# A change to a kernel

A Trainium2 kernel in Tile for eight cores. Each change is traced through the code before it is run; then its result is given, and at the end why.

## The kernel

This version passes the check below.

~~~python
import concourse.bass as bass
from concourse import mybir
F32 = mybir.dt.float32
BF16 = mybir.dt.bfloat16
F16 = mybir.dt.float16
ACT = mybir.ActivationFunctionType
ALU = mybir.AluOpType
AX = mybir.AxisListType
NT = 3
L = 750
S = 375
D = 256
NE = 8
EPS = 1e-5
LAST = S - 2 * 128
def input_shard_spec():
    return {"x": (("core_a", "core_b", "hbm"), None, None)}
def kernel(tc, ins, outs):
    nc = tc.nc
    pe, dve, act, pool, sp = nc.tensor, nc.vector, nc.scalar, nc.gpsimd, nc.sync
    out = outs[0]
    with (
        tc.tile_pool(name="const", bufs=1) as const,
        tc.tile_pool(name="wk", bufs=2) as wk,
        tc.tile_pool(name="att", bufs=3) as att,
        tc.tile_pool(name="psS", bufs=2, space=bass.MemoryType.PSUM) as psS,
        tc.tile_pool(name="psT", bufs=2, space=bass.MemoryType.PSUM) as psT,
        tc.tile_pool(name="psM", bufs=2, space=bass.MemoryType.PSUM) as psM,
    ):
        def ct(shape, dt, name):
            return const.tile(shape, dt, name=name)
        x_sb = ct([128, NT, 512], BF16, "x_sb")
        dve.memset(x_sb[:, 2, :], 0.0)
        xv = ins["x"].rearrange("a (t k) c -> (a t) (k c)", k=2)
        sp.dma_start(out=x_sb[:, 0, :], in_=xv[0:128])
        cw_sb = ct([128, 2, 512], BF16, "cw_sb")
        act.dma_start(out=cw_sb[:], in_=ins["L0_tok_conv_w"].rearrange("(h p) i k -> p h (i k)", p=128))
        sp.dma_start(out=x_sb[:, 1, :], in_=xv[128:256])
        sp.dma_start(out=x_sb[0:LAST, 2, :], in_=xv[256:S])
        gam = ct([128, D], BF16, "gam")
        bet = ct([128, D], BF16, "bet")
        cb = ct([128, D], BF16, "cb")
        pool.dma_start(out=cb[:], in_=ins["L0_tok_conv_b"][:].partition_broadcast(128))
        pool.dma_start(out=gam[:], in_=ins["L0_tok_ln_gamma"][:].partition_broadcast(128))
        pool.dma_start(out=bet[:], in_=ins["L0_tok_ln_beta"][:].partition_broadcast(128))
        wq_sb = ct([128, 8, D], BF16, "wq_sb")
        wqv = ins["L0_attn_Wq"].rearrange("(x u j d) c -> u x d j c", x=2, u=2, j=4, d=64)
        for u in range(2):
            for xx in range(2):
                act.dma_start(out=wq_sb[u * 64:(u + 1) * 64, xx * 4:(xx + 1) * 4, :], in_=wqv[u, xx])
        wk_sb = ct([128, 2, D], BF16, "wk_sb")
        act.dma_start(out=wk_sb[:], in_=ins["L0_attn_Wk"].rearrange("(h p) c -> p h c", p=128))
        wv_sb = ct([128, 2, D], BF16, "wv_sb")
        act.dma_start(out=wv_sb[:], in_=ins["L0_attn_Wv"].rearrange("(h p) c -> p h c", p=128))
        wo_sb = ct([128, 2, 1024], BF16, "wo_sb")
        sp.dma_start(out=wo_sb[:], in_=ins["L0_attn_Wo"].rearrange("(h p) c -> p h c", p=128))
        wg1 = ct([128, 2, 64], BF16, "wg1")
        sp.dma_start(out=wg1[:], in_=ins["L0_ffn_wg1"].rearrange("(k p) g -> p k g", p=128))
        bg1b = ct([64, 1], BF16, "bg1b")
        sp.dma_start(out=bg1b[:], in_=ins["L0_ffn_bg1"].rearrange("(g o) -> g o", o=1))
        wg2b = ct([64, NE], BF16, "wg2b")
        sp.dma_start(out=wg2b[:], in_=ins["L0_ffn_wg2"][:, :])
        win = ct([128, NE, 2, 512], BF16, "win")
        wout = ct([128, NE, 4, D], BF16, "wout")
        for e in range(NE):
            sp.dma_start(out=win[:, e], in_=ins["L0_ffn_w_in"][e].rearrange("(k p) f -> p k f", p=128))
            sp.dma_start(out=wout[:, e], in_=ins["L0_ffn_w_out"][e].rearrange("(f p) d -> p f d", p=128))
        idb = ct([128, 128], BF16, "idb")
        idh = ct([128, 128], F16, "idh")
        cmask = ct([128, 128], F16, "cmask")
        emask = ct([128, 128], F16, "emask")
        for t in (idb, idh):
            dve.memset(t[:], 0.0)
            pool.affine_select(out=t[:], in_=t[:], compare_op=ALU.not_equal, fill=1.0, base=0,
                               pattern=[[-1, 128]], channel_multiplier=1)
        dve.memset(cmask[:], 0.0)
        pool.affine_select(out=cmask[:], in_=cmask[:], compare_op=ALU.is_ge, fill=-100.0, base=0,
                           pattern=[[-1, 128]], channel_multiplier=1)
        dve.memset(emask[:], 0.0)
        pool.affine_select(out=emask[:], in_=emask[:], compare_op=ALU.is_gt, fill=-100.0, base=0,
                           pattern=[[1, 128]], channel_multiplier=-1)
        nhalf = ct([128, 1], F32, "nhalf")
        dve.memset(nhalf[:], -0.5)
        econ = ct([128, NE], F32, "econ")
        dve.memset(econ[:], 2.718281828459045)
        bg1 = ct([64, 1], F32, "bg1")
        pool.tensor_copy(out=bg1[:], in_=bg1b[:])
        wg2 = ct([64, NE], F32, "wg2")
        pool.tensor_copy(out=wg2[:], in_=wg2b[:])
        def transposes(blocks, dst, copy):
            pt = psT.tile([128, 8, 128], BF16, name="pt")
            for k, b in enumerate(blocks):
                pe.transpose(pt[:, k, :], b, idb[:])
            copy(out=dst, in_=pt[:, 0:len(blocks), :])
        cwT = ct([128, 4, D], BF16, "cwT")
        cwv = cw_sb[:].rearrange("p h (i k) -> p h k i", k=2)
        transposes([cwv[:, h, j // 2, (j % 2) * 128:(j % 2 + 1) * 128] for j in range(4) for h in range(2)],
                   cwT[:].rearrange("p j (h o) -> p (j h) o", h=2), dve.tensor_copy)
        xT = ct([128, 4, NT, 128], BF16, "xT")
        xs = ct([128, NT, D], F32, "xs")
        h_sb = ct([128, NT, D], F32, "h_sb")
        xnT = ct([128, 2, NT, 128], BF16, "xnT")
        def rstd_of(mv, name):
            ve = wk.tile([128, 1], F32, name=name + "v")
            pool.tensor_scalar(out=ve[:], in0=mv[:, 1:2], scalar1=EPS, scalar2=None, op0=ALU.add)
            r = wk.tile([128, 1], F32, name=name + "r")
            pool.tensor_tensor(out=r[:], in0=ve[:], in1=nhalf[:], op=ALU.pow)
            return r
        def norm(src, dst, name):
            st = wk.tile([128, 6], F32, name=name + "st")
            dve.bn_stats(out=st[:], in_=src)
            mv = wk.tile([128, 2], F32, name=name + "mv")
            dve.bn_aggr(out=mv[:], in_=st[:])
            r = rstd_of(mv, name)
            dve.tensor_scalar(out=dst, in0=src, scalar1=mv[:, 0:1], scalar2=r[:], op0=ALU.subtract, op1=ALU.mult)
        for i in range(NT):
            transposes([x_sb[:, i, j * 128:(j + 1) * 128] for j in range(4)], xT[:, :, i, :], act.copy)
            pool.tensor_tensor(out=xs[:, i, :], in0=x_sb[:, i, 0:256], in1=x_sb[:, i, 256:512], op=ALU.add)
            dve.scalar_tensor_tensor(out=xs[:, i, :], in0=xs[:, i, :], scalar=0.5, in1=cb[:], op0=ALU.mult, op1=ALU.add)
            ps = psM.tile([128, 512], F32, name="m")
            for j in range(4):
                pe.matmul(ps[:, 0:D], lhsT=xT[:, j, i, :], rhs=cwT[:, j, :], start=(j == 0), stop=(j == 3))
            y = wk.tile([128, D], F32, name="y")
            dve.tensor_tensor(out=y[:], in0=ps[:, 0:D], in1=xs[:, i, :], op=ALU.add)
            yn = wk.tile([128, D], F32, name="yn")
            norm(y[:], yn[:], "n0")
            dve.tensor_tensor(out=yn[:], in0=yn[:], in1=gam[:], op=ALU.mult)
            dve.tensor_tensor(out=h_sb[:, i, :], in0=yn[:], in1=bet[:], op=ALU.add)
            xn = wk.tile([128, D], BF16, name="xn")
            norm(h_sb[:, i, :], xn[:], "n1")
            transposes([xn[:, 0:128], xn[:, 128:256]], xnT[:, :, i, :], act.copy)
        wqT = ct([128, 2, 8, 128], BF16, "wqT")
        for kc in range(2):
            transposes([wq_sb[:, m, kc * 128:(kc + 1) * 128] for m in range(8)], wqT[:, kc], dve.tensor_copy)
        wkvT = ct([128, 2, 512], BF16, "wkvT")
        transposes([w[:, hh, kc * 128:(kc + 1) * 128] for kc in range(2) for w in (wk_sb, wv_sb) for hh in range(2)],
                   wkvT[:].rearrange("p k (m c) -> p (k m) c", m=4), dve.tensor_copy)
        woT = ct([128, 8, D], BF16, "woT")
        for ch in range(2):
            transposes([wo_sb[:, ch, m * 128:(m + 1) * 128] for m in range(8)],
                       woT[:, :, ch * 128:(ch + 1) * 128], dve.tensor_copy)
        QT = ct([128, 8, NT, 128], BF16, "QT")
        KT = ct([128, 2, NT, 128], BF16, "KT")
        V = ct([128, NT, 4, 65], BF16, "V")
        dve.memset(V[:], 1.0)
        xa = xnT[:].rearrange("p k t n -> p k (t n)")
        for xx in range(2):
            ps = psM.tile([128, 512], F32, name="m")
            for kc in range(2):
                pe.matmul(ps[:, 0:384], lhsT=wkvT[:, kc, xx * 128:(xx + 1) * 128], rhs=xa[:, kc, :], start=(kc == 0), stop=(kc == 1))
            dve.tensor_copy(out=KT[:, xx].rearrange("p t n -> p (t n)"), in_=ps[:, 0:384])
        for i in range(NT):
            ps = psM.tile([128, 512], F32, name="m")
            for kc in range(2):
                pe.matmul(ps[:, 0:D], lhsT=xnT[:, kc, i, :], rhs=wkvT[:, kc, 256:512], start=(kc == 0), stop=(kc == 1))
            dve.tensor_copy(out=V[:, i, :, 0:64], in_=ps[:, 0:D].rearrange("p (g d) -> p g d", g=4))
        for m in range(8):
            ps = psM.tile([128, 512], F32, name="m")
            for kc in range(2):
                pe.matmul(ps[:, 0:384], lhsT=wqT[:, kc, m, :], rhs=xa[:, kc, :], start=(kc == 0), stop=(kc == 1))
            (act.copy if m % 2 else dve.tensor_copy)(out=QT[:, m].rearrange("p t n -> p (t n)"), in_=ps[:, 0:384])
        SC = 1.0 / 8.0 / 30.0
        O_sb = [ct([128, 16, 64], BF16, "O%d" % i) for i in range(NT)]
        def attention(i):
            K = (i + 1) * 128
            nj = 4 >> i
            if i == 2:
                nj = 1
            nh = 2 * nj
            KA = KT[:].rearrange("p x t n -> p x (t n)")
            for xx in range(2):
                for j0 in range(0, 4, nj):
                    s = psS.tile([128, 2, 512], F32, name="s")
                    for jj in range(nj):
                        for u in range(2):
                            pe.matmul(s[:, u, jj * K:(jj + 1) * K],
                                      lhsT=QT[u * 64:(u + 1) * 64, xx * 4 + j0 + jj, i, :],
                                      rhs=KA[u * 64:(u + 1) * 64, xx, 0:K], start=True, stop=True)
                    t = att.tile([128, nh, K], F16, name="t%d" % i)
                    tu = t[:].rearrange("p (u j) k -> p u (j k)", u=2)
                    act.activation(out=tu, in_=s[:, :, 0:nj * K], func=ACT.Tanh, scale=SC)
                    pool.tensor_tensor(out=t[:, :, K - 128:K], in0=t[:, :, K - 128:K],
                                       in1=cmask[:].unsqueeze(1).to_broadcast([128, nh, 128]), op=ALU.add)
                    if i == 2:
                        pool.tensor_tensor(out=t[:, :, 0:128], in0=t[:, :, 0:128],
                                           in1=emask[:].unsqueeze(1).to_broadcast([128, nh, 128]), op=ALU.add)
                    f1 = att.tile([128, nh, K // 2], F16, name="f1%d" % i)
                    dve.tensor_tensor(out=f1[:], in0=t[:, :, 0:K // 2], in1=t[:, :, K // 2:K], op=ALU.max)
                    f2 = att.tile([128, nh, K // 4], F16, name="f2%d" % i)
                    dve.tensor_tensor(out=f2[:], in0=f1[:, :, 0:K // 4], in1=f1[:, :, K // 4:K // 2], op=ALU.max)
                    mx = att.tile([128, nh], F32, name="mx%d" % i)
                    dve.tensor_reduce(out=mx[:], in_=f2[:], axis=AX.X, op=ALU.max)
                    nm = att.tile([128, nh], F32, name="nm%d" % i)
                    dve.tensor_scalar(out=nm[:], in0=mx[:], scalar1=-30.0, scalar2=None, op0=ALU.mult)
                    p = att.tile([128, nh, K], F16, name="p%d" % i)
                    for hh in range(nh):
                        act.activation(out=p[:, hh, :], in_=t[:, hh, :], func=ACT.Exp, scale=30.0, bias=nm[:, hh:hh + 1])
                    nb = i + 1
                    pt = psT.tile([128, 8, 128], F16, name="pt")
                    for hh in range(nh):
                        for b in range(nb):
                            pe.transpose(pt[:, hh * nb + b, :], p[:, hh, b * 128:(b + 1) * 128], idh[:])
                    pT = att.tile([128, 8, 128], F16, name="pT")
                    dve.tensor_copy(out=pT[:, 0:nh * nb, :], in_=pt[:, 0:nh * nb, :])
                    for u in range(2):
                        o = psM.tile([128, 512], F32, name="m")
                        ov = o[:, 0:nj * 65].rearrange("p (j d) -> p j d", j=nj)
                        for jj in range(nj):
                            hh = u * nj + jj
                            for b in range(nb):
                                pe.matmul(ov[:, jj, :], lhsT=pT[:, hh * nb + b, :], rhs=V[:, b, 2 * xx + u, :],
                                          start=(b == 0), stop=(b == nb - 1))
                        rc = att.tile([128, nj, 1], F32, name="rc%d" % i)
                        dve.reciprocal(out=rc[:], in_=ov[:, :, 64:65])
                        h0 = 4 * (2 * xx + u) + j0
                        dve.tensor_tensor(out=O_sb[i][:, h0:h0 + nj, :], in0=ov[:, :, 0:64],
                                          in1=rc[:].to_broadcast([128, nj, 64]), op=ALU.mult)
        h2 = ct([128, NT, D], F32, "h2")
        x2T = ct([128, NT, 2, 128], BF16, "x2T")
        gates = ct([128, NT, NE], F32, "gates")
        def project(i):
            of = O_sb[i][:].rearrange("p h d -> p (h d)")
            oT = wk.tile([128, 8, 128], BF16, name="oT")
            transposes([of[:, m * 128:(m + 1) * 128] for m in range(8)], oT[:], dve.tensor_copy)
            ps = psM.tile([128, 512], F32, name="m")
            for m in range(8):
                pe.matmul(ps[:, 0:D], lhsT=oT[:, m, :], rhs=woT[:, m, :], start=(m == 0), stop=(m == 7))
            dve.tensor_tensor(out=h2[:, i, :], in0=ps[:, 0:D], in1=h_sb[:, i, :], op=ALU.add)
            xn2 = wk.tile([128, D], BF16, name="xn2")
            norm(h2[:, i, :], xn2[:], "n2")
            transposes([xn2[:, 0:128], xn2[:, 128:256]], x2T[:, i], dve.tensor_copy)
        def route(i):
            ps = psM.tile([128, 512], F32, name="m")
            for kc in range(2):
                pe.matmul(ps[0:64, 0:128], lhsT=wg1[:, kc, :], rhs=x2T[:, i, kc, :], start=(kc == 0), stop=(kc == 1))
            gT = wk.tile([64, 128], F32, name="gT")
            act.activation(out=gT[:], in_=ps[0:64, 0:128], func=ACT.Gelu, bias=bg1[:], scale=1.0)
            lp = psM.tile([128, 512], F32, name="m")
            pe.matmul(lp[:, 0:NE], lhsT=gT[:], rhs=wg2[:], start=True, stop=True)
            lg = wk.tile([128, NE], F32, name="lg")
            dve.tensor_copy(out=lg[:], in_=lp[:, 0:NE])
            mx = wk.tile([128, 8], F32, name="mx8")
            dve.max(out=mx[:], in_=lg[:])
            dl = wk.tile([128, NE], F32, name="dl")
            dve.tensor_scalar(out=dl[:], in0=lg[:], scalar1=mx[:, 0:1], scalar2=None, op0=ALU.subtract)
            ex = wk.tile([128, NE], F32, name="ex")
            pool.tensor_tensor(out=ex[:], in0=econ[:], in1=dl[:], op=ALU.pow)
            sm = wk.tile([128, 1], F32, name="sm")
            dve.tensor_reduce(out=sm[:], in_=ex[:], axis=AX.X, op=ALU.add)
            rs = wk.tile([128, 1], F32, name="rs")
            dve.reciprocal(out=rs[:], in_=sm[:])
            sel = wk.tile([128, NE], F32, name="sel")
            dve.tensor_scalar(out=sel[:], in0=lg[:], scalar1=mx[:, 1:2], scalar2=rs[:], op0=ALU.is_ge, op1=ALU.mult)
            dve.tensor_tensor(out=gates[:, i, :], in0=ex[:], in1=sel[:], op=ALU.mult)
        ob = [ct([128, D], BF16, "ob%d" % i) for i in range(NT)]
        def moe(i):
            acc = h2[:, i, :]
            for e0 in range(0, NE, 2):
                hp = psS.tile([128, 2, 512], F32, name="s")
                for ee in range(2):
                    for f in range(4):
                        for kc in range(2):
                            pe.matmul(hp[:, ee, f * 128:(f + 1) * 128], lhsT=win[:, e0 + ee, kc, f * 128:(f + 1) * 128],
                                      rhs=x2T[:, i, kc, :], start=(kc == 0), stop=(kc == 1))
                hT = att.tile([128, 2, 4, 128], BF16, name="hT")
                act.activation(out=hT[:].rearrange("p e f n -> p e (f n)"), in_=hp[:], func=ACT.Gelu)
                op = psM.tile([128, 512], F32, name="m")
                for ee in range(2):
                    for f in range(4):
                        pe.matmul(op[:, ee * D:(ee + 1) * D], lhsT=hT[:, ee, f, :], rhs=wout[:, e0 + ee, f, :],
                                  start=(f == 0), stop=(f == 3))
                for ee in range(2):
                    e = e0 + ee
                    if e == NE - 1:
                        dst = ob[i][:]
                    else:
                        nacc = wk.tile([128, D], F32, name="acc")
                        dst = nacc[:]
                    dve.scalar_tensor_tensor(out=dst, in0=op[:, ee * D:(ee + 1) * D], scalar=gates[:, i, e:e + 1],
                                             in1=acc, op0=ALU.mult, op1=ALU.add)
                    acc = dst
        ev = [ct([128, 8, D], BF16, "ev%d" % i) for i in range(NT)]
        for i in range(NT):
            attention(i)
            project(i)
        with tc.collective(replica_groups=[list(range(8))], shared_outs=[e[:] for e in ev], sems=NT) as cc:
            for i in range(NT):
                route(i)
                moe(i)
                inc = cc.remote_dma_broadcast_einops(ev[i][:], ob[i][:], remote_sem=cc.sems[i], repeat="R p f -> S p R f")
                cc.wait_inc(cc.sems[i], inc, acquire=[ev[i][:]])
                n = 128 if i < 2 else LAST
                sp.dma_start(out=out[:, i * 128:i * 128 + n, :].rearrange("r p f -> p r f"), in_=ev[i][0:n])
~~~

## The check

Each version is built for the chip and then run in the instruction-level simulator with its race detector on. The run must end, and the outputs must be finite and agree with the reference within bounds. A version can fail by a data race, a semaphore race, a deadlock, NaN or inf, wrong values, a read of memory that it has not written, or a refusal by the build. The simulator fills memory that was never written with NaN and refuses most reads of bytes that still belong to an earlier tile. Tile gives a tile its slot at its first write; tiles of one tag take their slots in the order in which the code first writes them, while other ready work may be reordered; a deadlock over slots is found when the kernel is built.

## Change 1, to the kernel above

~~~diff
--- before.py
+++ after.py
@@ -21,203 +21,224 @@
     out = outs[0]
     with (
         tc.tile_pool(name="const", bufs=1) as const,
-        tc.tile_pool(name="wk", bufs=2) as wk,
-        tc.tile_pool(name="att", bufs=3) as att,
+        tc.tile_pool(name="wk", bufs=3) as wk,
+        tc.tile_pool(name="att", bufs=4) as att,
         tc.tile_pool(name="psS", bufs=2, space=bass.MemoryType.PSUM) as psS,
         tc.tile_pool(name="psT", bufs=2, space=bass.MemoryType.PSUM) as psT,
         tc.tile_pool(name="psM", bufs=2, space=bass.MemoryType.PSUM) as psM,
     ):
         def ct(shape, dt, name):
             return const.tile(shape, dt, name=name)
+        idb = ct([128, 128], BF16, "idb")
+        idl = ct([128, 128], BF16, "idl")
+        idh = ct([128, 128], F16, "idh")
+        for t, v in ((idb, 1.0), (idl, 0.5), (idh, 1.0)):
+            dve.memset(t[:], 0.0)
+            pool.affine_select(out=t[:], in_=t[:], compare_op=ALU.not_equal, fill=v, base=0,
+                               pattern=[[-1, 128]], channel_multiplier=1)
         x_sb = ct([128, NT, 512], BF16, "x_sb")
+        cw_sb = ct([128, 2, 512], BF16, "cw_sb")
+        cb0 = ct([128, D], BF16, "cb0")
+        on0 = ct([128, 128], BF16, "on0")
         dve.memset(x_sb[:, 2, :], 0.0)
-        xv = ins["x"].rearrange("a (t k) c -> (a t) (k c)", k=2)
-        sp.dma_start(out=x_sb[:, 0, :], in_=xv[0:128])
-        cw_sb = ct([128, 2, 512], BF16, "cw_sb")
-        act.dma_start(out=cw_sb[:], in_=ins["L0_tok_conv_w"].rearrange("(h p) i k -> p h (i k)", p=128))
-        sp.dma_start(out=x_sb[:, 1, :], in_=xv[128:256])
-        sp.dma_start(out=x_sb[0:LAST, 2, :], in_=xv[256:S])
-        gam = ct([128, D], BF16, "gam")
-        bet = ct([128, D], BF16, "bet")
-        cb = ct([128, D], BF16, "cb")
-        pool.dma_start(out=cb[:], in_=ins["L0_tok_conv_b"][:].partition_broadcast(128))
-        pool.dma_start(out=gam[:], in_=ins["L0_tok_ln_gamma"][:].partition_broadcast(128))
-        pool.dma_start(out=bet[:], in_=ins["L0_tok_ln_beta"][:].partition_broadcast(128))
-        wq_sb = ct([128, 8, D], BF16, "wq_sb")
-        wqv = ins["L0_attn_Wq"].rearrange("(x u j d) c -> u x d j c", x=2, u=2, j=4, d=64)
-        for u in range(2):
-            for xx in range(2):
-                act.dma_start(out=wq_sb[u * 64:(u + 1) * 64, xx * 4:(xx + 1) * 4, :], in_=wqv[u, xx])
-        wk_sb = ct([128, 2, D], BF16, "wk_sb")
-        act.dma_start(out=wk_sb[:], in_=ins["L0_attn_Wk"].rearrange("(h p) c -> p h c", p=128))
-        wv_sb = ct([128, 2, D], BF16, "wv_sb")
-        act.dma_start(out=wv_sb[:], in_=ins["L0_attn_Wv"].rearrange("(h p) c -> p h c", p=128))
-        wo_sb = ct([128, 2, 1024], BF16, "wo_sb")
-        sp.dma_start(out=wo_sb[:], in_=ins["L0_attn_Wo"].rearrange("(h p) c -> p h c", p=128))
-        wg1 = ct([128, 2, 64], BF16, "wg1")
-        sp.dma_start(out=wg1[:], in_=ins["L0_ffn_wg1"].rearrange("(k p) g -> p k g", p=128))
-        bg1b = ct([64, 1], BF16, "bg1b")
-        sp.dma_start(out=bg1b[:], in_=ins["L0_ffn_bg1"].rearrange("(g o) -> g o", o=1))
-        wg2b = ct([64, NE], BF16, "wg2b")
-        sp.dma_start(out=wg2b[:], in_=ins["L0_ffn_wg2"][:, :])
-        win = ct([128, NE, 2, 512], BF16, "win")
-        wout = ct([128, NE, 4, D], BF16, "wout")
-        for e in range(NE):
-            sp.dma_start(out=win[:, e], in_=ins["L0_ffn_w_in"][e].rearrange("(k p) f -> p k f", p=128))
-            sp.dma_start(out=wout[:, e], in_=ins["L0_ffn_w_out"][e].rearrange("(f p) d -> p f d", p=128))
-        idb = ct([128, 128], BF16, "idb")
-        idh = ct([128, 128], F16, "idh")
-        cmask = ct([128, 128], F16, "cmask")
-        emask = ct([128, 128], F16, "emask")
-        for t in (idb, idh):
-            dve.memset(t[:], 0.0)
-            pool.affine_select(out=t[:], in_=t[:], compare_op=ALU.not_equal, fill=1.0, base=0,
-                               pattern=[[-1, 128]], channel_multiplier=1)
-        dve.memset(cmask[:], 0.0)
-        pool.affine_select(out=cmask[:], in_=cmask[:], compare_op=ALU.is_ge, fill=-100.0, base=0,
-                           pattern=[[-1, 128]], channel_multiplier=1)
-        dve.memset(emask[:], 0.0)
-        pool.affine_select(out=emask[:], in_=emask[:], compare_op=ALU.is_gt, fill=-100.0, base=0,
-                           pattern=[[1, 128]], channel_multiplier=-1)
+        dve.memset(cb0[:], 0.0)
+        dve.memset(on0[:], 1.0)
         nhalf = ct([128, 1], F32, "nhalf")
         dve.memset(nhalf[:], -0.5)
         econ = ct([128, NE], F32, "econ")
         dve.memset(econ[:], 2.718281828459045)
+        xv = ins["x"].rearrange("a (t k) c -> (a t) (k c)", k=2)
+        gam = ct([128, D], BF16, "gam")
+        bet = ct([128, D], BF16, "bet")
+        wq_sb = ct([128, 8, D], BF16, "wq_sb")
+        wk_sb = ct([128, 2, D], BF16, "wk_sb")
+        wv_sb = ct([128, 2, D], BF16, "wv_sb")
+        wo_sb = ct([128, 2, 1024], BF16, "wo_sb")
+        wg1 = ct([128, 2, 64], BF16, "wg1")
+        bg1b = ct([64, 1], BF16, "bg1b")
+        wg2b = ct([64, NE], BF16, "wg2b")
+        win = ct([128, NE, 2, 512], BF16, "win")
+        wout = ct([128, NE, 4, D], BF16, "wout")
+        sp.dma_start(out=x_sb[:, 0, :], in_=xv[0:128])
+        act.dma_start(out=cw_sb[:], in_=ins["L0_tok_conv_w"].rearrange("(h p) i k -> p h (i k)", p=128))
+        sp.dma_start(out=x_sb[:, 1, :], in_=xv[128:256])
+        sp.dma_start(out=x_sb[0:LAST, 2, :], in_=xv[256:S])
+        act.dma_start(out=cb0[0:1, :], in_=ins["L0_tok_conv_b"].rearrange("(a c) -> a c", a=1))
+        sp.dma_start(out=wq_sb[:], in_=ins["L0_attn_Wq"].rearrange("(m p) c -> p m c", p=128))
+        sp.dma_start(out=gam[:], in_=ins["L0_tok_ln_gamma"][:].partition_broadcast(128))
+        sp.dma_start(out=bet[:], in_=ins["L0_tok_ln_beta"][:].partition_broadcast(128))
+        sp.dma_start(out=wk_sb[:], in_=ins["L0_attn_Wk"].rearrange("(h p) c -> p h c", p=128))
+        sp.dma_start(out=wv_sb[:], in_=ins["L0_attn_Wv"].rearrange("(h p) c -> p h c", p=128))
+        sp.dma_start(out=wo_sb[:], in_=ins["L0_attn_Wo"].rearrange("(h p) c -> p h c", p=128))
+        sp.dma_start(out=wg1[:], in_=ins["L0_ffn_wg1"].rearrange("(k p) g -> p k g", p=128))
+        sp.dma_start(out=bg1b[:], in_=ins["L0_ffn_bg1"].rearrange("(g o) -> g o", o=1))
+        sp.dma_start(out=wg2b[:], in_=ins["L0_ffn_wg2"][:, :])
+        for e in range(0, NE, 2):
+            for ee in range(2):
+                sp.dma_start(out=win[:, e + ee], in_=ins["L0_ffn_w_in"][e + ee].rearrange("(k p) f -> p k f", p=128))
+            for ee in range(2):
+                sp.dma_start(out=wout[:, e + ee], in_=ins["L0_ffn_w_out"][e + ee].rearrange("(f p) d -> p f d", p=128))
         bg1 = ct([64, 1], F32, "bg1")
-        pool.tensor_copy(out=bg1[:], in_=bg1b[:])
         wg2 = ct([64, NE], F32, "wg2")
-        pool.tensor_copy(out=wg2[:], in_=wg2b[:])
-        def transposes(blocks, dst, copy):
+        def transposes(blocks, dst, copy, dt=BF16, ident=None):
             pt = psT.tile([128, 8, 128], BF16, name="pt")
             for k, b in enumerate(blocks):
                 pe.transpose(pt[:, k, :], b, idb[:])
             copy(out=dst, in_=pt[:, 0:len(blocks), :])
         cwT = ct([128, 4, D], BF16, "cwT")
         cwv = cw_sb[:].rearrange("p h (i k) -> p h k i", k=2)
+        xT = ct([128, NT, 4, 128], BF16, "xT")
+        h_sb = ct([128, NT, D], F32, "h_sb")
+        xnT = ct([128, NT, 2, 128], BF16, "xnT")
+        def xpose_x(i, copy):
+            transposes([x_sb[:, i, j * 128:(j + 1) * 128] for j in range(4)], xT[:, i], copy)
+        xpose_x(0, dve.tensor_copy)
         transposes([cwv[:, h, j // 2, (j % 2) * 128:(j % 2 + 1) * 128] for j in range(4) for h in range(2)],
                    cwT[:].rearrange("p j (h o) -> p (j h) o", h=2), dve.tensor_copy)
-        xT = ct([128, 4, NT, 128], BF16, "xT")
-        xs = ct([128, NT, D], F32, "xs")
-        h_sb = ct([128, NT, D], F32, "h_sb")
-        xnT = ct([128, 2, NT, 128], BF16, "xnT")
-        def rstd_of(mv, name):
+        xpose_x(1, act.copy)
+        xpose_x(2, act.copy)
+        def stats(src, name):
+            st = wk.tile([128, 6], F32, name=name + "st")
+            dve.bn_stats(out=st[:], in_=src)
+            mv = wk.tile([128, 2], F32, name=name + "mv")
+            dve.bn_aggr(out=mv[:], in_=st[:])
             ve = wk.tile([128, 1], F32, name=name + "v")
             pool.tensor_scalar(out=ve[:], in0=mv[:, 1:2], scalar1=EPS, scalar2=None, op0=ALU.add)
             r = wk.tile([128, 1], F32, name=name + "r")
             pool.tensor_tensor(out=r[:], in0=ve[:], in1=nhalf[:], op=ALU.pow)
-            return r
-        def norm(src, dst, name):
-            st = wk.tile([128, 6], F32, name=name + "st")
-            dve.bn_stats(out=st[:], in_=src)
-            mv = wk.tile([128, 2], F32, name=name + "mv")
-            dve.bn_aggr(out=mv[:], in_=st[:])
-            r = rstd_of(mv, name)
-            dve.tensor_scalar(out=dst, in0=src, scalar1=mv[:, 0:1], scalar2=r[:], op0=ALU.subtract, op1=ALU.mult)
-        for i in range(NT):
-            transposes([x_sb[:, i, j * 128:(j + 1) * 128] for j in range(4)], xT[:, :, i, :], act.copy)
-            pool.tensor_tensor(out=xs[:, i, :], in0=x_sb[:, i, 0:256], in1=x_sb[:, i, 256:512], op=ALU.add)
-            dve.scalar_tensor_tensor(out=xs[:, i, :], in0=xs[:, i, :], scalar=0.5, in1=cb[:], op0=ALU.mult, op1=ALU.add)
+            return mv, r
+        def conv(i):
             ps = psM.tile([128, 512], F32, name="m")
             for j in range(4):
-                pe.matmul(ps[:, 0:D], lhsT=xT[:, j, i, :], rhs=cwT[:, j, :], start=(j == 0), stop=(j == 3))
-            y = wk.tile([128, D], F32, name="y")
-            dve.tensor_tensor(out=y[:], in0=ps[:, 0:D], in1=xs[:, i, :], op=ALU.add)
-            yn = wk.tile([128, D], F32, name="yn")
-            norm(y[:], yn[:], "n0")
-            dve.tensor_tensor(out=yn[:], in0=yn[:], in1=gam[:], op=ALU.mult)
-            dve.tensor_tensor(out=h_sb[:, i, :], in0=yn[:], in1=bet[:], op=ALU.add)
-            xn = wk.tile([128, D], BF16, name="xn")
-            norm(h_sb[:, i, :], xn[:], "n1")
-            transposes([xn[:, 0:128], xn[:, 128:256]], xnT[:, :, i, :], act.copy)
-        wqT = ct([128, 2, 8, 128], BF16, "wqT")
-        for kc in range(2):
-            transposes([wq_sb[:, m, kc * 128:(kc + 1) * 128] for m in range(8)], wqT[:, kc], dve.tensor_copy)
-        wkvT = ct([128, 2, 512], BF16, "wkvT")
-        transposes([w[:, hh, kc * 128:(kc + 1) * 128] for kc in range(2) for w in (wk_sb, wv_sb) for hh in range(2)],
-                   wkvT[:].rearrange("p k (m c) -> p (k m) c", m=4), dve.tensor_copy)
-        woT = ct([128, 8, D], BF16, "woT")
-        for ch in range(2):
-            transposes([wo_sb[:, ch, m * 128:(m + 1) * 128] for m in range(8)],
-                       woT[:, :, ch * 128:(ch + 1) * 128], dve.tensor_copy)
-        QT = ct([128, 8, NT, 128], BF16, "QT")
+                pe.matmul(ps[:, 0:D], lhsT=xT[:, i, j, :], rhs=cwT[:, j, :], start=(j == 0), stop=False)
+            pe.matmul(ps[:, 0:D], lhsT=on0[:], rhs=cb0[:], start=False, stop=False)
+            for j in range(4):
+                pe.matmul(ps[:, (j % 2) * 128:(j % 2 + 1) * 128], lhsT=xT[:, i, j, :], rhs=idl[:], start=False, stop=(j == 3))
+            return ps
+        def ln_front(i, ps):
+            mv, r = stats(ps[:, 0:D], "n0")
+            a = wk.tile([128, D], F32, name="a")
+            dve.scalar_tensor_tensor(out=a[:], in0=ps[:, 0:D], scalar=mv[:, 0:1], in1=gam[:], op0=ALU.subtract, op1=ALU.mult)
+            dve.scalar_tensor_tensor(out=h_sb[:, i, :], in0=a[:], scalar=r[:], in1=bet[:], op0=ALU.mult, op1=ALU.add)
+        def ln_apply(src, name, dst):
+            mv, r = stats(src, name)
+            dve.tensor_scalar(out=dst, in0=src, scalar1=mv[:, 0:1], scalar2=r[:], op0=ALU.subtract, op1=ALU.mult)
+        QT = ct([128, NT, 8, 128], BF16, "QT")
         KT = ct([128, 2, NT, 128], BF16, "KT")
         V = ct([128, NT, 4, 65], BF16, "V")
-        dve.memset(V[:], 1.0)
-        xa = xnT[:].rearrange("p k t n -> p k (t n)")
-        for xx in range(2):
+        pool.memset(V[:, :, :, 64:65], 1.0)
+        pool.tensor_copy(out=bg1[:], in_=bg1b[:])
+        pool.tensor_copy(out=wg2[:], in_=wg2b[:])
+        wqT = ct([128, 2, 1024], BF16, "wqT")
+        wkvT = ct([128, 2, 512], BF16, "wkvT")
+        woT = ct([128, 8, D], BF16, "woT")
+        def front_b(i):
+            xn = wk.tile([128, D], BF16, name="xn")
+            ln_apply(h_sb[:, i, :], "n1", xn[:])
+            transposes([xn[:, 0:128], xn[:, 128:256]], xnT[:, i], dve.tensor_copy)
+        def qkv(i):
             ps = psM.tile([128, 512], F32, name="m")
+            for xx in range(2):
+                for kc in range(2):
+                    pe.matmul(ps[:, xx * 128:(xx + 1) * 128], lhsT=wkvT[:, kc, xx * 128:(xx + 1) * 128], rhs=xnT[:, i, kc, :],
+                              start=(kc == 0), stop=(kc == 1))
             for kc in range(2):
-                pe.matmul(ps[:, 0:384], lhsT=wkvT[:, kc, xx * 128:(xx + 1) * 128], rhs=xa[:, kc, :], start=(kc == 0), stop=(kc == 1))
-            dve.tensor_copy(out=KT[:, xx].rearrange("p t n -> p (t n)"), in_=ps[:, 0:384])
-        for i in range(NT):
-            ps = psM.tile([128, 512], F32, name="m")
-            for kc in range(2):
-                pe.matmul(ps[:, 0:D], lhsT=xnT[:, kc, i, :], rhs=wkvT[:, kc, 256:512], start=(kc == 0), stop=(kc == 1))
-            dve.tensor_copy(out=V[:, i, :, 0:64], in_=ps[:, 0:D].rearrange("p (g d) -> p g d", g=4))
-        for m in range(8):
-            ps = psM.tile([128, 512], F32, name="m")
-            for kc in range(2):
-                pe.matmul(ps[:, 0:384], lhsT=wqT[:, kc, m, :], rhs=xa[:, kc, :], start=(kc == 0), stop=(kc == 1))
-            (act.copy if m % 2 else dve.tensor_copy)(out=QT[:, m].rearrange("p t n -> p (t n)"), in_=ps[:, 0:384])
+                pe.matmul(ps[:, 256:512], lhsT=xnT[:, i, kc, :], rhs=wkvT[:, kc, 256:512], start=(kc == 0), stop=(kc == 1))
+            dve.tensor_copy(out=KT[:, :, i, :], in_=ps[:, 0:256].rearrange("p (x n) -> p x n", x=2))
+            dve.tensor_copy(out=V[:, i, :, 0:64], in_=ps[:, 256:512].rearrange("p (g d) -> p g d", g=4))
+            qs = psS.tile([128, 2, 512], F32, name="s")
+            for m in range(8):
+                xx, j = divmod(m, 4)
+                for kc in range(2):
+                    pe.matmul(qs[:, xx, j * 128:(j + 1) * 128], lhsT=wqT[:, kc, m * 128:(m + 1) * 128], rhs=xnT[:, i, kc, :], start=(kc == 0), stop=(kc == 1))
+            qv = qs[:].rearrange("p x (j n) -> p x j n", j=4)
+            act.copy(out=QT[:, i, 0:4, :], in_=qv[:, 0])
+            (act.copy if i == 0 else dve.tensor_copy)(out=QT[:, i, 4:8, :], in_=qv[:, 1])
+        pss = [conv(0), conv(1)]
+        ln_front(0, pss[0])
+        pss.append(conv(2))
+        for kc in range(2):
+            pt = psT.tile([128, 8, 128], BF16, name="pt")
+            for m in range(8):
+                pe.transpose(pt[:, m, :], wq_sb[:, m, kc * 128:(kc + 1) * 128], idb[:])
+            for xx in range(2):
+                act.copy(out=wqT[:, kc, xx * 512:(xx + 1) * 512].rearrange("c (j u d) -> c u j d", u=2, j=4),
+                         in_=pt[:, xx * 4:(xx + 1) * 4, :].rearrange("c m o -> c (m o)").rearrange("c (u j d) -> c u j d", u=2, j=4))
+        transposes([w[:, hh, kc * 128:(kc + 1) * 128] for kc in range(2) for w in (wk_sb, wv_sb) for hh in range(2)],
+                   wkvT[:].rearrange("p k (m c) -> p (k m) c", m=4), act.copy)
+        front_b(0)
+        ln_front(1, pss[1])
+        ln_front(2, pss[2])
+        qkv(0)
+        front_b(1)
+        front_b(2)
         SC = 1.0 / 8.0 / 30.0
         O_sb = [ct([128, 16, 64], BF16, "O%d" % i) for i in range(NT)]
-        def attention(i):
+        KA = KT[:].rearrange("p x t n -> p x (t n)")
+        NJ = (4, 2, 1)
+        def stage_a(u):
+            i, xx, j0 = u
             K = (i + 1) * 128
-            nj = 4 >> i
+            nj = NJ[i]
+            nh = 2 * nj
+            s = psS.tile([128, 2, 512], F32, name="s")
+            for jj in range(nj):
+                for v in range(2):
+                    pe.matmul(s[:, v, jj * K:(jj + 1) * K], lhsT=QT[v * 64:(v + 1) * 64, i, xx * 4 + j0 + jj, :],
+                              rhs=KA[v * 64:(v + 1) * 64, xx, 0:K], start=True, stop=True)
+            t = att.tile([128, nh, K], F16, name="t%d" % i)
+            act.activation(out=t[:].rearrange("p (u j) k -> p u (j k)", u=2), in_=s[:, :, 0:nj * K], func=ACT.Tanh, scale=SC)
+            pool.affine_select(out=t[:, :, K - 128:K], in_=t[:, :, K - 128:K], compare_op=ALU.is_ge, fill=-100.0, base=0,
+                               pattern=[[0, nh], [-1, 128]], channel_multiplier=1)
             if i == 2:
-                nj = 1
+                pool.affine_select(out=t[:, :, 0:128], in_=t[:, :, 0:128], compare_op=ALU.is_gt, fill=-100.0, base=0,
+                                   pattern=[[0, nh], [1, 128]], channel_multiplier=-1)
+            f1 = att.tile([128, nh, K // 2], F16, name="f1%d" % i)
+            dve.tensor_tensor(out=f1[:], in0=t[:, :, 0:K // 2], in1=t[:, :, K // 2:K], op=ALU.max)
+            f2 = att.tile([128, nh, K // 4], F16, name="f2%d" % i)
+            dve.tensor_tensor(out=f2[:], in0=f1[:, :, 0:K // 4], in1=f1[:, :, K // 4:K // 2], op=ALU.max)
+            mx = att.tile([128, nh], F32, name="mx%d" % i)
+            dve.tensor_reduce(out=mx[:], in_=f2[:], axis=AX.X, op=ALU.max)
+            nm = att.tile([128, nh], F32, name="nm%d" % i)
+            dve.tensor_scalar(out=nm[:], in0=mx[:], scalar1=-30.0, scalar2=None, op0=ALU.mult)
+            return t, nm
+        def stage_b(u, t, nm):
+            i, xx, j0 = u
+            K = (i + 1) * 128
+            nj = NJ[i]
             nh = 2 * nj
-            KA = KT[:].rearrange("p x t n -> p x (t n)")
-            for xx in range(2):
-                for j0 in range(0, 4, nj):
-                    s = psS.tile([128, 2, 512], F32, name="s")
-                    for jj in range(nj):
-                        for u in range(2):
-                            pe.matmul(s[:, u, jj * K:(jj + 1) * K],
-                                      lhsT=QT[u * 64:(u + 1) * 64, xx * 4 + j0 + jj, i, :],
-                                      rhs=KA[u * 64:(u + 1) * 64, xx, 0:K], start=True, stop=True)
-                    t = att.tile([128, nh, K], F16, name="t%d" % i)
-                    tu = t[:].rearrange("p (u j) k -> p u (j k)", u=2)
-                    act.activation(out=tu, in_=s[:, :, 0:nj * K], func=ACT.Tanh, scale=SC)
-                    pool.tensor_tensor(out=t[:, :, K - 128:K], in0=t[:, :, K - 128:K],
-                                       in1=cmask[:].unsqueeze(1).to_broadcast([128, nh, 128]), op=ALU.add)
-                    if i == 2:
-                        pool.tensor_tensor(out=t[:, :, 0:128], in0=t[:, :, 0:128],
-                                           in1=emask[:].unsqueeze(1).to_broadcast([128, nh, 128]), op=ALU.add)
-                    f1 = att.tile([128, nh, K // 2], F16, name="f1%d" % i)
-                    dve.tensor_tensor(out=f1[:], in0=t[:, :, 0:K // 2], in1=t[:, :, K // 2:K], op=ALU.max)
-                    f2 = att.tile([128, nh, K // 4], F16, name="f2%d" % i)
-                    dve.tensor_tensor(out=f2[:], in0=f1[:, :, 0:K // 4], in1=f1[:, :, K // 4:K // 2], op=ALU.max)
-                    mx = att.tile([128, nh], F32, name="mx%d" % i)
-                    dve.tensor_reduce(out=mx[:], in_=f2[:], axis=AX.X, op=ALU.max)
-                    nm = att.tile([128, nh], F32, name="nm%d" % i)
-                    dve.tensor_scalar(out=nm[:], in0=mx[:], scalar1=-30.0, scalar2=None, op0=ALU.mult)
-                    p = att.tile([128, nh, K], F16, name="p%d" % i)
-                    for hh in range(nh):
-                        act.activation(out=p[:, hh, :], in_=t[:, hh, :], func=ACT.Exp, scale=30.0, bias=nm[:, hh:hh + 1])
-                    nb = i + 1
-                    pt = psT.tile([128, 8, 128], F16, name="pt")
-                    for hh in range(nh):
-                        for b in range(nb):
-                            pe.transpose(pt[:, hh * nb + b, :], p[:, hh, b * 128:(b + 1) * 128], idh[:])
-                    pT = att.tile([128, 8, 128], F16, name="pT")
-                    dve.tensor_copy(out=pT[:, 0:nh * nb, :], in_=pt[:, 0:nh * nb, :])
-                    for u in range(2):
-                        o = psM.tile([128, 512], F32, name="m")
-                        ov = o[:, 0:nj * 65].rearrange("p (j d) -> p j d", j=nj)
-                        for jj in range(nj):
-                            hh = u * nj + jj
-                            for b in range(nb):
-                                pe.matmul(ov[:, jj, :], lhsT=pT[:, hh * nb + b, :], rhs=V[:, b, 2 * xx + u, :],
-                                          start=(b == 0), stop=(b == nb - 1))
-                        rc = att.tile([128, nj, 1], F32, name="rc%d" % i)
-                        dve.reciprocal(out=rc[:], in_=ov[:, :, 64:65])
-                        h0 = 4 * (2 * xx + u) + j0
-                        dve.tensor_tensor(out=O_sb[i][:, h0:h0 + nj, :], in0=ov[:, :, 0:64],
-                                          in1=rc[:].to_broadcast([128, nj, 64]), op=ALU.mult)
+            nb = i + 1
+            p = att.tile([128, nh, K], F16, name="p%d" % i)
+            for hh in range(nh):
+                act.activation(out=p[:, hh, :], in_=t[:, hh, :], func=ACT.Exp, scale=30.0, bias=nm[:, hh:hh + 1])
+            pt = psT.tile([128, 8, 128], F16, name="pt")
+            for hh in range(nh):
+                for b in range(nb):
+                    pe.transpose(pt[:, hh * nb + b, :], p[:, hh, b * 128:(b + 1) * 128], idh[:])
+            pT = att.tile([128, 8, 128], F16, name="pT")
+            dve.tensor_copy(out=pT[:, 0:nh * nb, :], in_=pt[:, 0:nh * nb, :])
+            og = O_sb[i][:].rearrange("p (x u j) d -> p x u j d", x=2, u=2)
+            for v0, nv in (((0, 1), (1, 1)) if i == 0 else ((0, 2),)):
+                o = psM.tile([128, 512], F32, name="m")
+                n = nv * nj
+                ov = o[:, 0:n * 65].rearrange("p (h d) -> p h d", h=n)
+                for q in range(n):
+                    hh = v0 * nj + q
+                    for b in range(nb):
+                        pe.matmul(ov[:, q, :], lhsT=pT[:, hh * nb + b, :], rhs=V[:, b, 2 * xx + hh // nj, :],
+                                  start=(b == 0), stop=(b == nb - 1))
+                rc = att.tile([128, n, 1], F32, name="rc%d" % i)
+                dve.reciprocal(out=rc[:], in_=ov[:, :, 64:65])
+                dve.tensor_tensor(out=og[:, xx, v0:v0 + nv, j0:j0 + nj, :],
+                                  in0=ov[:, :, 0:64].rearrange("p (u j) d -> p u j d", u=nv),
+                                  in1=rc[:].rearrange("p (u j) o -> p u j o", u=nv).to_broadcast([128, nv, nj, 64]), op=ALU.mult)
         h2 = ct([128, NT, D], F32, "h2")
         x2T = ct([128, NT, 2, 128], BF16, "x2T")
         gates = ct([128, NT, NE], F32, "gates")
+        def wo_prep():
+            for ch in range(2):
+                transposes([wo_sb[:, ch, m * 128:(m + 1) * 128] for m in range(8)],
+                           woT[:, :, ch * 128:(ch + 1) * 128], dve.tensor_copy)
         def project(i):
             of = O_sb[i][:].rearrange("p h d -> p (h d)")
             oT = wk.tile([128, 8, 128], BF16, name="oT")
@@ -227,7 +248,7 @@
                 pe.matmul(ps[:, 0:D], lhsT=oT[:, m, :], rhs=woT[:, m, :], start=(m == 0), stop=(m == 7))
             dve.tensor_tensor(out=h2[:, i, :], in0=ps[:, 0:D], in1=h_sb[:, i, :], op=ALU.add)
             xn2 = wk.tile([128, D], BF16, name="xn2")
-            norm(h2[:, i, :], xn2[:], "n2")
+            ln_apply(h2[:, i, :], "n2", xn2[:])
             transposes([xn2[:, 0:128], xn2[:, 128:256]], x2T[:, i], dve.tensor_copy)
         def route(i):
             ps = psM.tile([128, 512], F32, name="m")
@@ -280,14 +301,45 @@
                                              in1=acc, op0=ALU.mult, op1=ALU.add)
                     acc = dst
         ev = [ct([128, 8, D], BF16, "ev%d" % i) for i in range(NT)]
-        for i in range(NT):
-            attention(i)
-            project(i)
-        with tc.collective(replica_groups=[list(range(8))], shared_outs=[e[:] for e in ev], sems=NT) as cc:
-            for i in range(NT):
-                route(i)
-                moe(i)
-                inc = cc.remote_dma_broadcast_einops(ev[i][:], ob[i][:], remote_sem=cc.sems[i], repeat="R p f -> S p R f")
-                cc.wait_inc(cc.sems[i], inc, acquire=[ev[i][:]])
-                n = 128 if i < 2 else LAST
-                sp.dma_start(out=out[:, i * 128:i * 128 + n, :].rearrange("r p f -> p r f"), in_=ev[i][0:n])
+        def send(cc, i):
+            inc = cc.remote_dma_broadcast_einops(ev[i][:], ob[i][:], remote_sem=cc.sems[i], repeat="R p f -> S p R f")
+            cc.wait_inc(cc.sems[i], inc, acquire=[ev[i][:]])
+            n = 128 if i < 2 else LAST
+            sp.dma_start(out=out[:, i * 128:i * 128 + n, :].rearrange("r p f -> p r f"), in_=ev[i][0:n])
+        units = {i: [(i, xx, j0) for xx in range(2) for j0 in range(0, 4, NJ[i])] for i in range(NT)}
+        pend = []
+        def drain(depth):
+            while len(pend) > depth:
+                v, st = pend.pop(0)
+                stage_b(v, *st)
+        def push(us, depth=1):
+            for u in us:
+                pend.append((u, stage_a(u)))
+                drain(depth)
+        with (
+            tc.manual_schedule(engines={mybir.EngineType.Activation}),
+            tc.collective(replica_groups=[list(range(8))], shared_outs=[e[:] for e in ev], sems=NT) as cc,
+        ):
+            push(units[0])
+            qkv(1)
+            qkv(2)
+            push(units[2][:2])
+            wo_prep()
+            project(0)
+            push(units[2][2:6])
+            route(0)
+            moe(0)
+            push(units[2][6:])
+            push(units[1][:1])
+            send(cc, 0)
+            push(units[1][1:2])
+            project(2)
+            push(units[1][2:])
+            drain(0)
+            route(2)
+            moe(2)
+            send(cc, 2)
+            project(1)
+            route(1)
+            moe(1)
+            send(cc, 1)
~~~

### Trace

1. Hunks in diff order.
 - Pools: `wk` goes from 2 to 3 buffers and `att` from 3 to 4; the PSUM pools keep 2 each.
 - Constants: `idl` (0.5 diagonal), `cb0` and `on0` are new; `cb`, `cmask`, `emask` and `xs` go.
 - Loads: most move to the SP queue, and `wq_sb` is loaded with plain row blocks.
 - Front: the residual and bias move into the PSUM group of `conv`; `ln_front` folds gamma and beta; `xT`, `xnT` and `QT` are re-laid by token tile; `qkv(i)` replaces three loops.
 - Weights: `wqT` takes the head permutation in its copy.
 - Attention: `stage_a`/`stage_b` with a pending list; masks become `affine_select`; O gets 4-D views.
 - Tail: units, projections, experts and sends are interleaved in the order 0, 2, 1, under `tc.manual_schedule` for Activation and inside the collective.

2. SBUF space per partition.
 - const: the inputs from `x_sb` to `wg2b`, with identities and constants, come to 18230 B. `win` and `wout` add 32768, `bg1` and `wg2` 36, giving 51034. Then `cwT` 2048, `xT` 3072, `h_sb` 3072, `xnT` 1536, `QT` 6144, `KT` 1536, `V` 1560, `wqT` 4096, `wkvT` 2048, `woT` 4096, O 6144, `h2` 3072, `x2T` 1536, `gates` 96, `ob` 1536, `ev` 12288: 104914.
 - att: t 5632, f1 2816, f2 1408, p 5632, pT 2048, hT 2048, small 152: 19736, times 4 is 78944.
 - wk: 5920 times 3 is 17760.
 - The total is 201618 B. The Trainium skill's SBUF page gives about 208 KiB usable, so about 11,200 B remain before padding of small tiles. It fits.

3. PSUM space. `s` is 4096 B, two banks, times 2. `pt` is 2048 B times 2 and `m` is 2048 B times 2. That is 8 banks, as before.

4. Does `conv` compute the same sum? The j = 0 matmul with `start` covers columns 0:256; j = 1..3 accumulate. `on0` is all ones and `cb0` is zero but for row 0, so that matmul adds `cb0[0, n]` to every row. For j = 0 and 2, `lhsT=xT[:, i, j, :], rhs=idl[:]` adds half of x columns 0:128 and 256:384 to output columns 0:128; j = 1 and 3 add to 128:256. This equals 0.5*(x[0:256]+x[256:512])+cb. No second start falls inside the group. Columns 0:128 never see `stop=True`, since j = 2 has it false. By the Trainium skill's PSUM page the last flag has no effect, so the values stand; whether a builder check minds it is not visible.

5. Who writes `cb0` rows 1..127? `dve.memset(cb0[:], 0.0)` precedes the one-row DMA, and Tile orders the overlapping writes. `x_sb[:, 2, :]` is likewise zeroed before its 119 rows arrive.

6. `ln_front`: `a = (ps - mean) * gam`, then `h = a * r + bet`, algebraically the old normalisation. Each instruction has one PSUM tensor (`ps`) and one SBUF tensor, which is legal. `stats` reads PSUM through `bn_stats`, 256 F32 elements.

7. psM slots at the front: conv(0) and conv(1) hold both; `ln_front(0, pss[0])` comes before `conv(2)`, which takes the first slot. `front_b(0)` uses only psT. `qkv(0)` follows `ln_front(1)` and `ln_front(2)`. No cycle there.

8. Wq permutation. Row index is x*512+u*256+j*64+d. Transposed, `pt` flat column m*128+o is that row. For xx = 1 the copy takes m = 4..7, splits (u j d) and writes `(j u d)`, that is column 512+j*128+u*64+d. The old load put row (x,u,j,d) at partition u*64+d of slot 4x+j: the same. Three free dimensions on ScalarE fit a 4-D pattern.

9. `qkv(i)`. K groups at columns 0:128 and 128:256 finish kc = 0, 1 one after the other, and V takes 256:512; a later start clears bits but not finished data. `qs` fills bank xx with four groups in turn, and ScalarE and VectorE read different banks, `qv[:, 0]` and `qv[:, 1]`. Column 64 of V comes from `pool.memset(V[:, :, :, 64:65], 1.0)`, and 0:64 from the copy.

10. `stage_a` banks: v = 0 uses rows 0:64 and writes `s[:, 0]`; v = 1 uses rows 64:128 and writes `s[:, 1]`. Different row tiles, different banks. Widths nj*K are 512, 512 and 384.

11. Masks. Keep where p - k >= 0, else -100; for i = 2 keep block 0 where k - p > 0. The pattern `[[0, nh], [-1, 128]]` covers nh*128 elements for nh = 8, 4, 2. Replacing instead of adding -100 makes no difference after exp at scale 30. The diagonal is kept, so each row has a finite maximum. GpSimd touches SBUF only.

12. `stage_b`. Transposes: 8, 8 and 6 blocks into 8. For i = 0, two passes with n = 4; q = 3, v0 = 1 gives hh = 7 and V head 2*xx+1. For i = 1, n = 4 over u = 0, 1, with `ov` 260 columns. For i = 2, n = 2. The O destination x, u, j is head 4*(2x+u)+j, the old `h0`. The widest VectorE operand is [2, 2, 64], three free dimensions, which a 3-D pattern holds. `rc` broadcasts its last dimension.

13. Pending list. `push(units[0])` leaves (0,1,0) pending; the first unit of tile 2 drains it, so `project(0)` sees both units. Before that, `qkv(1)` and `qkv(2)` have filled K, V and Q for tile 2. After `units[2][6:]` and `units[1][:2]` only the second tile-1 unit is pending, so `project(2)` sees all eight. `drain(0)` precedes `project(1)`. `wo_prep()` precedes every `project`.

14. Can ScalarE in written order deadlock on slots? At most two units are live, so t and nm need 2 of 4. `s` is freed by its Tanh, which is written in the same stage. `route` holds at most two `m` tiles, and `moe` one at a time with `acc` needing 2 of 3. Each tag is first written in code order, so the earliest unfinished instruction always finds its slot. Work behind `send(cc, 0)` does not feed that send.

15. Sends run 0, 2, 1 on every core, each with its own `cc.sems[i]`, `ev[i]` and `ob[i]`; one increment meets each wait. The output DMA follows `acquire=[ev[i][:]]`. Tile 2 sends 119 rows to rows 256:375.

16. DMA casts are allowed only from GpSimd, and gamma, beta and the conv bias left that queue. Their DRAM dtype is not printed; `bg1b` and all weights already loaded through SP into BF16, which points to BF16 inputs.

17. Weighing. No certain fault appears. Remaining risks are the unstopped half group in `conv`, the builder's handling of `manual_schedule` beside the collective, and the dtype in step 16. The riskiest new access is the permuted `wqT` copy, closed by `"c (j u d) -> c u j d"` in step 8. The forecast is a pass.

Verdict before the run: it passes the check (chance of passing: 80 in 100).

### Result

The version passed the check.

## Why change 1 passed

A near version produced NaN or inf:

~~~text
concourse.bass_interp.WorkerFailure: Worker process crashed during simulation: 3 (exit code 1), 7 (exit code 1)
Worker 3 raised bass_rust.NonfiniteError: pt_1455 has 32768 nan elements, 25%
(The other workers' errors are in this exception's `raised`, and on stderr.)
~~~

From that version to this one:

~~~diff
--- before.py
+++ after.py
@@ -309,10 +309,12 @@
         units = {i: [(i, xx, j0) for xx in range(2) for j0 in range(0, 4, NJ[i])] for i in range(NT)}
         pend = []
+        def drain(depth):
+            while len(pend) > depth:
+                v, st = pend.pop(0)
+                stage_b(v, *st)
         def push(us, depth=1):
             for u in us:
                 pend.append((u, stage_a(u)))
-                while len(pend) > depth:
-                    v, st = pend.pop(0)
-                    stage_b(v, *st)
+                drain(depth)
         with (
             tc.manual_schedule(engines={mybir.EngineType.Activation}),
@@ -329,9 +331,10 @@
             moe(0)
             push(units[2][6:])
-            push(units[1][:2])
+            push(units[1][:1])
             send(cc, 0)
+            push(units[1][1:2])
             project(2)
             push(units[1][2:])
-            push([], 0)
+            drain(0)
             route(2)
             moe(2)
~~~

The place that could most easily have broken is the pending list. `push` drains only to `depth=1`, so one unit always stays open after it. After `push(units[1][2:])` that unit is (1, 1, 2), and only `drain(0)` runs its `stage_b` before `project(1)` reads all of `O_sb[1]`.

The near version wrote `push([], 0)`. There the `while` stood inside `for u in us`, so an empty list never reached it and the last unit was never drained. With nj = 2 that unit should write heads 10, 11, 14 and 15. Those are columns 640:768 and 896:1024 of the flattened O tile, which are blocks 5 and 7 of the eight that `project` transposes. Two blocks are 2 × 128 × 128 = 32768 elements, 25% of a `pt` tile, exactly as the message counts. The message does not name the source, so the transposes of `project(1)` are the likely site.

The deciding rule is Python's own loop rule, from the code, together with the checker's NaN fill of unwritten memory. The other difference, splitting `push(units[1][:2])` around `send(cc, 0)`, leaves the order of units unchanged and cannot cause this. The remaining risks closed in the trace stand: head permutation, banks, masks and slots.

On a chip. No chip run of this version is shown, and a pass in the simulator leaves that open.

The trace in hindsight. The forecast was right. Step 13 decided it, walking the pending list to "`drain(0)` precedes `project(1)`"; the last step nevertheless ranked the `wqT` copy as riskiest.

Step 15 is false in "one increment meets each wait". `repeat=` is a push in which eight senders each add to every receiver's semaphore, 16 in all or 32 for a Shared destination. `wait_inc` only declares that count, and the output DMA waits through `acquire=`.

Step 6 is false in "Each instruction has one PSUM tensor": that holds for the first instruction of `ln_front` only, since the second reads `a` and `bet`, both in SBUF. Both forms are legal, so the forecast is untouched.

Step 16 is false in "all weights already loaded through SP": the earlier version loaded `cw_sb`, `wq_sb`, `wk_sb` and `wv_sb` with `act.dma_start`. That queue is not GpSimd's either, so the inference about casts survives.

The space sums in step 2 recount to 201618 B and about 11,200 B left. Step 16 rested on unprinted input dtypes and step 14 on unprinted `manual_schedule` behaviour. The pass settles both for the checker, and also the unstopped half group of step 4.

To carry over. When a loop is turned into a software pipeline with a pending list, run the final flush by hand with an empty input and confirm that the last unit's writer executes before its first reader.
